# A change to a kernel

A Trainium2 kernel in raw Bass. Each change is traced through the code before it is run; then its result is given, and at the end why.

## The inputs

From the reference program:

~~~python
kernel_name = 'mk_adaln_d2_jaxref_r8_0ae4ef'
~~~

The reference program's inputs, by name, type and shape:

~~~text
L0_attn_x: float32 [4, 1024, 128]
L0_attn_Wxproj: float32 [96, 128]
L0_attn_Wdt: float32 [1, 64]
L0_attn_bdt: float32 [1]
L0_attn_Wxs: float32 [16, 128]
L0_attn_A_log: float32 [1, 16]
L0_attn_Wout: float32 [128, 16]
L0_attn_Dp: float32 [128]
L0_ffn_Wg: float32 [16, 128]
L0_ffn_W1: float32 [16, 128, 128]
L0_ffn_b1: float32 [16, 128]
L0_ffn_W2: float32 [16, 128, 128]
L0_ffn_b2: float32 [16, 128]
L0_ffn_W3: float32 [16, 128, 128]
L0_ffn_b3: float32 [16, 128]
L0_c: float32 [4, 128]
L0_wmod: float32 [128, 768]
L1_attn_Wq: float32 [128, 128]
L1_attn_Wk: float32 [128, 128]
L1_attn_Wv: float32 [128, 128]
L1_attn_Wo: float32 [128, 128]
L1_attn_rel_emb: float32 [32, 16]
L1_ffn_ln1_w: float32 [128]
L1_ffn_ln1_b: float32 [128]
L1_ffn_q_w: float32 [128, 128]
L1_ffn_q_b: float32 [128]
L1_ffn_k_w: float32 [128, 128]
L1_ffn_k_b: float32 [128]
L1_ffn_v_w: float32 [128, 128]
L1_ffn_v_b: float32 [128]
L1_ffn_o_w: float32 [128, 128]
L1_ffn_o_b: float32 [128]
L1_ffn_ln2_w: float32 [128]
L1_ffn_ln2_b: float32 [128]
L1_ffn_router_w: float32 [128, 16]
L1_ffn_fc1_w: float32 [16, 128, 512]
L1_ffn_fc1_b: float32 [16, 512]
L1_ffn_fc2_w: float32 [16, 512, 128]
L1_ffn_fc2_b: float32 [16, 128]
L1_c: float32 [4, 128]
L1_wmod: float32 [128, 768]
~~~

## The kernel

This version passes the check below. Parts that the changes do not touch are left out, as marked.

~~~python
from contextlib import ExitStack
import concourse.bass as bass
from concourse import mybir
F32 = mybir.dt.float32
BF16 = mybir.dt.bfloat16
I32 = mybir.dt.int32
ALU = mybir.AluOpType
ACT = mybir.ActivationFunctionType
AX = mybir.AxisListType
P = 128
B, L, D = 4, 1024, 128
TOK = B * L
NT = TOK // P
TB = L // P
CH = 512
# ... lines 16 to 20 left out
E = 16
H, HD = 16, 8
# ... lines 23 to 29 left out
CAP = 2 * (TOK // E)
KEEP = 1.0 - 0.2
NEG = -1.0e30
C_ID, C_TRI, C_MA, C_MB = 0, 128, 256, 384
C_FIRST, C_SLOT, C_OH = 512, 528, 544
# ... lines 35 to 40 left out
        self.eng, self.sem, self.at, self.base = eng, sem, 0, 0
# ... lines 42 to 49 left out
def load_and_modulate(nc, k, m):
    with ExitStack() as c:
# ... lines 52 to 63 left out
        chain = nc.alloc_semaphore("mod_chain")
# ... lines 65 to 68 left out
        with nc.Block() as block:
# ... lines 70 to 79 left out
            def _(act):
                act.wait_ge(loaded, 5 * 16)
                nc.scalar.activation(cS[:], cT[:], ACT.Silu).then_inc(silu_done, 1)
                for i in range(len(k.row_of)):
                    act.wait_ge(rows_ready, i + 1)
                    nc.scalar.copy(k.row[:, i, :, :].rearrange("p b d -> p (b d)"), k.ps[:, i, :]).then_inc(rows_kept, 1)
# ... lines 86 to 121 left out
        ins = nc.vector.bn_stats(k.stats[:, t, :], src[:, t, :])
# ... lines 123 to 137 left out
def normalise(nc, k, tag, src, dst, scale_of, shift_of, loads, measured=0):
    QT = CH // P
    SLOTS = 4
    with ExitStack() as c:
        def sb(name, shape, dt=F32):
            return c.enter_context(nc.sbuf_tensor(tag + name, shape, dt))
        mean, var, rstd, dif, shift = (sb(n, [P, NT]) for n in ("mean", "var", "rstd", "dif", "shift"))
        xn = sb("xn", [P, SLOTS, QT, D])
        var_ready, sd_ready, chain, rstd_ready, dve_xn, pool_xn, turned, kept = (
            nc.alloc_semaphore(tag + n) for n in ("var_r", "sd", "chain", "rstd", "dve_xn", "pool_xn", "turned", "kept"))
        with nc.Block() as block:
            block.sync(loads)
            @block.vector
            def _(dve):
# ... lines 152 to 156 left out
                for i in range(NCH):
                    if i >= SLOTS:
                        dve.wait_ge(turned, i - SLOTS + 1)
                    for j in range(QT - 1):
                        t = i * QT + j
                        nc.vector.tensor_scalar(xn[:, i % SLOTS, j, :], src[:, t, :], col(mean, t), col(rstd, t),
                                                ALU.subtract, ALU.mult).then_inc(dve_xn, 1)
            @block.gpsimd
            def _(pool):
                pool.wait_ge(rstd_ready, 1)
                for i in range(NCH):
# ... lines 168 to 170 left out
                    nc.gpsimd.tensor_scalar(xn[:, i % SLOTS, QT - 1, :], src[:, t, :], col(mean, t), col(rstd, t),
                                            ALU.subtract, ALU.mult).then_inc(pool_xn, 1)
            @block.scalar
            def _(act):
                act.wait_ge(var_ready, 1)
                nc.scalar.activation(var[:], var[:], ACT.Sqrt).then_inc(sd_ready, 1)
                for i in range(NCH):
                    act.wait_ge(turned, i + 1)
                    b = i * CH // L
                    nc.scalar.activation(dst[:, i * CH:(i + 1) * CH], k.ps[:, i % SLOTS, :], ACT.Identity,
                                         bias=shift_of(b), scale=scale_of(b)).then_inc(kept, 1)
            @block.tensor
            def _(pe):
                for i in range(NCH):
                    if i >= SLOTS:
                        pe.wait_ge(kept, i - SLOTS + 1)
# ... lines 187 to 194 left out
def scan_sublayer(nc, k, m):
    with ExitStack() as c:
        def sb(name, shape, dt=F32):
            return c.enter_context(nc.sbuf_tensor("ss_" + name, shape, dt))
# ... lines 199 to 207 left out
        loaded, dtw, dtw_kept, proj, chain, act_done, y_ready, aready = (
            nc.alloc_semaphore("ss_" + n) for n in
# ... lines 210 to 220 left out
        with nc.Block() as block:
            @block.tensor
            def _(pe):
# ... lines 224 to 226 left out
                for i in range(4):
                    for half in range(2):
                        for b in range(B):
                            w = wdtx[:] if i == 0 else wp[:, i - 1, :]
                            at = b * L + half * CH
# ... lines 232 to 244 left out
            def _(act):
                act.wait_ge(w_ready, 2)
                nc.scalar.activation(aneg[:], col[:, 0:1], ACT.Exp).then_inc(act_done, 1)
# ... lines 248 to 250 left out
                nc.scalar.activation(e1[:], e1[:], ACT.Exp, scale=-1.0).then_inc(act_done, 1)
# ... lines 252 to 254 left out
                nc.scalar.activation(abar[:], z[:], ACT.Exp).then_inc(act_done, 1)
# ... lines 256 to 288 left out
CT = CH // P
def rank(nc, ch, v, n, before, js):
# ... lines 291 to 299 left out
    ch.eng.wait_ge(ch.sem, ch.base + ch.at)
def first_mixture(nc, k, m, by_distance):
    GR, PER, TOPG, TOPK, ROUTE = 4, E // 4, 2, 4, 2.5
    with ExitStack() as c:
        def sb(name, shape, dt=F32):
            return c.enter_context(nc.sbuf_tensor("gm_" + name, shape, dt))
# ... lines 306 to 320 left out
        (gate_in, loaded, logits, sig, chain, w_ready, w_turned, wT_ready, b2_done, y_begun, up, silu, prod, down,
         added, gated_step) = (
            nc.alloc_semaphore("gm_" + n) for n in
# ... lines 324 to 337 left out
        with nc.Block() as block:
            @block.sync
            def _(sp):
                by_distance.spread_out(sp)
                sp.wait_ge(zero_set, 2)
                sp.dma_start(k.rows_in[0:E * CAP, 0:D].rearrange("(p a) d -> p a d", p=P),
                             zero[:, 0:D].unsqueeze(1).broadcast_to([P, E * CAP // P, D])).then_inc(cleared, 16)
                sp.dma_start(k.rows_in[0:E * CAP, D:D + 1].bitcast(I32).rearrange("(p a) b -> p (a b)", p=P), m["unused_rows"],
                             allow_slow_non_contiguous=True).then_inc(cleared, 16)
                sp.dma_start(k.rows_out[0:2 * TOK, :].rearrange("(a p q) d -> p a (q d)", p=P, q=CH // D),
                             zero[:].unsqueeze(1).broadcast_to([P, 2 * TOK // (P * CH // D), CH])).then_inc(cleared, 16)
                for base in range(2):
                    last = 64 * base + ROWS
                    sp.dma_start(k.kop[last:last + 1, :, :, :].rearrange("p g a n -> p (g a) n"),
                                 row1[:].unsqueeze(1).broadcast_to([1, 2 * NG, L])).then_inc(cleared, 16)
                sp.wait_ge(cleared, (3 + 2) * 16)
            @block.tensor
            def _(pe):
                def upper(n, e, chunk):
# ... lines 357 to 359 left out
                    nc.tensor.matmul(k.ps[:, C + e % 2, :], w3[:, e, :], k.hT[:, tok], start=True, stop=True).then_inc(up, 1)
# ... lines 361 to 382 left out
                for bank, tiles in ((O, range(CT)), (G, range(CT, NT))):
                    for t in tiles:
                        ins = nc.tensor.matmul(k.ps[:, bank, t * E:(t + 1) * E], k.hT[:, t * P:(t + 1) * P], wg[:], start=True, stop=True)
                    ins.then_inc(logits, 1)
# ... lines 387 to 406 left out
            def _(act):
# ... lines 408 to 419 left out
                for i, (bank, t0, t1) in enumerate(((O, 0, CT), (G, CT, NT))):
                    act.wait_ge(logits, i + 1)
# ... lines 422 to 439 left out
            def _(dve):
                ch = Chain(dve, chain)
                def route(chunk, step):
                    tiles = bass.ds(chunk * CT, CT)
# ... lines 444 to 463 left out
                    elif step == 13:
# ... lines 465 to 467 left out
                        nc.vector.tensor_copy(w[:, tiles, :], wc[:]).then_inc(w_ready, 1)
# ... lines 469 to 512 left out
            def _(pool):
# ... lines 514 to 516 left out
                with pool.Fori(0, B) as b:
                    with pool.Fori(0, L // CH) as half:
                        chunk = b * (L // CH) + half
                        tiles = bass.ds(chunk * CT, CT)
# ... lines 521 to 523 left out
                        nc.gpsimd.tensor_tensor(gated[:], y[:, tiles, :], gate, ALU.mult).then_inc(gated_step, 1)
                        pool.wait_ge(gated_step, 2 * chunk + 2)
                        nc.gpsimd.tensor_tensor(k.x[:, tiles, :], k.x[:, tiles, :], gated[:], ALU.add).then_inc(gated_step, 1)
def attention_inputs(nc, m, a, c):
    def sb(name, shape):
        return c.enter_context(nc.sbuf_tensor(a.tag + name, shape, F32))
# ... lines 530 to 532 left out
    def loads(sp):
        sp.dma_start(a.w[:], m[a.tag + "w"]).then_inc(a.w_in, 16)
        sp.dma_start(a.bias[:], m[a.tag + "bias"]).then_inc(a.w_in, 16)
        sp.dma_start(a.vb[:], m[a.tag + "vb"].broadcast_to([P, D])).then_inc(a.w_in, 16)
        if a.causal:
            sp.dma_start(a.ob[:].rearrange("p b d -> p (b d)"), m["ca_ob"].broadcast_to([P, D])).then_inc(a.w_in, 16)
    return loads
def projection(nc, k, a):
# ... lines 541 to 549 left out
    part1, rest1, part2, rest2 = (
        [nc.alloc_semaphore(tag + f"{n}{o}") for o in "qk"] for n in ("part1_", "rest1_", "part2_", "rest2_"))
    PER = L // CH
    def part(o, n, i):
        return parts[:, i // PER % 2, o, n, i % PER * CH:(i % PER + 1) * CH]
# ... lines 555 to 585 left out
    def scalar(act):
        act.wait_ge(halved, 2)
        for i in range(NCH + 1):
            for o in range(2):
# ... lines 590 to 595 left out
                if i:
                    s = (i - 1) % SLOTS
                    act.wait_ge(rest1[o], i)
                    nc.scalar.copy(part(o, 1, i - 1), rest[:, s, o, :]).then_inc(part2[o], 1)
        for s in range(2):
            act.wait_ge(stored[s], B // 2 * 6 * 16)
    def gpsimd(pool):
        for i in range(NCH):
            for o in range(2):
                pool.wait_ge(part2[o], i + 1)
                nc.gpsimd.tensor_tensor(part(o, 2, i), rest[:, i % SLOTS, o, :], part(o, 1, i),
                                        ALU.subtract).then_inc(rest2[o], 1)
# ... lines 608 to 611 left out
    def vector(dve):
# ... lines 613 to 617 left out
        for i in range(NCH):
            s = i % SLOTS
            for o in range(2):
# ... lines 621 to 623 left out
                nc.vector.scalar_tensor_tensor(rest[:, s, o, :], k.ps[:, 2 * o + i % 2, :], bias[:, o:o + 1],
                                               part(o, 0, i), ALU.add, ALU.subtract).then_inc(rest1[o], 1)
# ... lines 626 to 628 left out
            row = a.vb[:].rearrange("p (t h d) -> p t h d", t=1, d=HD).broadcast_to([P, 4, H, HD])
            nc.vector.tensor_tensor(out, src, row, ALU.add).then_inc(v_kept, 1)
# ... lines 631 to 633 left out
ROWS = 6 * HD
NLOAD = 12 * 16
def load_operands(sp, k, a, b, g):
    for base in range(2):
        for o in range(2):
            row = 64 * base
            for n in (3, 2, 1):
                start = a.qk[o, g * HG + base, 3 - n if o == 0 else 0, :, bass.ds(b * L, L)]
                rows = bass.AP(start.tensor, start.offset, [[TOK, n * HD], [2 * 3 * HD * TOK, 2], [1, L]])
                slot = (k.qop, k.kop)[o][row:row + n * HD, g, :, :]
                sp.dma_start(slot, rows).then_inc(a.loads[g], 16)
                row += n * HD
def attend(nc, k, m, a):
# ... lines 647 to 655 left out
    NPAIR = HG // 2
    HB = CH // P
    def pieces():
        if not causal:
            order = ([1, 5, 2, 6, 0, 7, 3, 4], [3, 0, 6, 1, 5, 2, 7, 4])
# ... lines 661 to 670 left out
    PIECES = pieces()
    NP_ = len(PIECES)
# ... lines 673 to 676 left out
    first_of = {half: min(n for n in range(NP_) if half_of[n] == half) for half in range(2)}
    def width(n):
        i, q0, q1, at = PIECES[n][1][-1]
        return at + q1 - q0
    def near(n):
        i, q0, q1, at = PIECES[n][1][0]
# ... lines 683 to 687 left out
        for i, q0, q1, at in segs:
# ... lines 689 to 697 left out
        for var, i, s0, s1, at in cuts:
# ... lines 699 to 732 left out
    def plan():
# ... lines 734 to 768 left out
        for s in range(NU * NQ_):
# ... lines 770 to 782 left out
            values = value_cost(vn, pair)
# ... lines 784 to 813 left out
    with ExitStack() as c:
        def sb(name, shape, dt=F32):
            return c.enter_context(nc.sbuf_tensor(tag + name, shape, dt))
        def sem(name):
            return nc.alloc_semaphore(tag + name)
        qop, kop, loads, m_wo = k.qop, k.kop, a.loads, m[a.tag + "wo"]
        top = sb("top", [P, 2, 2, 2, NPAIR, HB])
# ... lines 821 to 860 left out
        with nc.Block() as block:
            @block.sync
            def _(sp):
                first.sync(sp)
                def largest(u, half):
                    b, g = where(u)
                    sp.wait_ge(a_read, turned_at[u, half] + 1)
                    for pair in range(NPAIR):
                        for base in range(2):
                            row, at = 64 * base + ROWS, (base * NPAIR + pair) * HB
                            sp.dma_start(qop[row:row + 1, g, pair, half * CH:(half + 1) * CH],
                                         negm[at:at + HB, half, :]).then_inc(mrow[g][half], 16)
# ... lines 873 to 895 left out
                def early_sums(s):
                    if s == FETCH_STEP:
# ... lines 898 to 900 left out
                        sp.dma_start(wo, m_wo.unsqueeze(1).broadcast_to([P, B, D])).then_inc(wo_in, 16)
# ... lines 902 to 946 left out
            def _(pe):
                first.tensor(pe)
                def top_turn(x):
                    u, half, t = ITEMS[x]
                    b, g = where(u)
                    slot = slot_of(x)
                    if t is None:
# ... lines 954 to 957 left out
                        nc.tensor.transpose(k.ps[0:HG * HB, slot, 0:P], top[:, 0, half, :, :, :].rearrange("p s r i -> p (s r i)"),
                                            k.cst[:, C_ID:C_ID + P]).then_inc(a_filled, 1)
# ... lines 960 to 1020 left out
                def late_turn(kind, b, half):
# ... lines 1022 to 1028 left out
                    elif kind == "back":
                        pe.wait_ge(late_read, place["turn", b, half] + 1)
# ... lines 1031 to 1071 left out
            def _(dve):
                def invert(b):
                    rows = few[0:KEPT if b == B - 1 else P, b, :]
                    dve.wait_ge(few_in[b], 16)
                    nc.vector.reciprocal(rows, rows).then_inc(inverted, 1)
                first.vector(dve)
                for x, (u, half, t) in enumerate(ITEMS):
                    b, g = where(u)
                    slot = slot_of(x)
# ... lines 1081 to 1083 left out
                    if t is None:
# ... lines 1085 to 1087 left out
                        nc.vector.tensor_scalar(negm[:, half, :], k.ps[0:HG * HB, slot, 0:P], -1.0, None, ALU.mult).then_inc(a_read, 1)
                        continue
                    pair, i, k0, k1 = t
                    nc.vector.tensor_reduce(top[:, k0 // CH, half, :, pair, i % HB], k.ps[:, slot:slot + 2, 0:k1 - k0],
                                            AX.X, ALU.max).then_inc(a_read, 1)
# ... lines 1093 to 1104 left out
                def add_rows(b, half):
# ... lines 1106 to 1109 left out
                    rows = a.dst[:, b * TB + half * HB:b * TB + (half + 1) * HB, :]
                    nc.vector.tensor_tensor(rows, rows, bank.rearrange("p (t d) -> p t d", d=D), ALU.add).then_inc(late_read, 1)
                def measure_rows(b, half):
                    dve.wait_ge(late_read, place["join", b, half] + 1)
                    measure(nc, k, a.dst, range(b * TB + half * HB, b * TB + (half + 1) * HB))
                def scale_turned(half):
                    bank = filled(place["turn", B - 1, half]).rearrange("p (n d) -> p n d", d=32)
                    nc.vector.reciprocal(inv[:], bank[:, :, HD]).then_inc(inv_ready, 1)
                    dve.wait_ge(inv_ready, half + 1)
                    nc.vector.tensor_tensor(turned[:], bank[:, :, 0:HD], inv[:].unsqueeze(2).broadcast_to([P, HB * HG, HD]),
# ... lines 1120 to 1145 left out
                else:
                    nc.vector.tensor_tensor(wo, wo, k.row[:, 1, :, :], ALU.mult).then_inc(wo_ready, 1)
# ... lines 1148 to 1170 left out
            def _(act):
# ... lines 1172 to 1180 left out
                for u in range(NU):
                    for t in range(NB_):
# ... lines 1183 to 1191 left out
                        nc.scalar.activation(ring[:, ring_of(u, n) * HG + t % HG, 0:width(n)],
                                             k.ps[:, B_BANK + bank_of(u, t), 0:width(n)], ACT.Exp).then_inc(exped, 1)
                copy_out(NU - 1, 1)
            @block.gpsimd
            def _(pool):
                first.gpsimd(pool)
                def values(u):
                    b, g = where(u)
                    src = a.v[:, b * TB:(b + 1) * TB, g * HG:(g + 1) * HG, :]
                    ins = nc.gpsimd.tensor_copy(vs[:, u % 2, 0, :, :, 0:VA], src)
                    if not causal:
                        for var, f in ((1, a.left), (2, a.right)):
                            by = f[:, g * HG:(g + 1) * HG].unsqueeze(1).unsqueeze(3).broadcast_to([P, TB, HG, VA])
                            ins = nc.gpsimd.tensor_tensor(vs[:, u % 2, var, :, :, 0:VA], src, by, ALU.mult)
                    ins.then_inc(vs_ready, 1)
                def next_values(u):
# ... lines 1208 to 1211 left out
                    values(u + 1)
                def select(u, n):
# ... lines 1214 to 1216 left out
                    for i, q0, q1, at in PIECES[n][1]:
                        if q0 == i * P:
                            w = ring[:, s:s + HG, at:at + P]
# ... lines 1220 to 1222 left out
                def weigh(u, n):
                    i, q0, q1, at = PIECES[n][1][0]
# ... lines 1225 to 1232 left out
                values(0)
                if causal:
                    for b in range(B):
                        rows = a.dst[:, b * TB:(b + 1) * TB, :]
                        nc.gpsimd.tensor_tensor(rows, rows, a.ob[:].broadcast_to([P, TB, D]), ALU.add).then_inc(ob_added, 1)
# ... lines 1238 to 1247 left out
def weight_sums(a, b, rows):
    return bass.AP(a.o.tensor, b * H * VA * L + HD * L, [[VA * L, rows // TB], [P, L // P], [1, P]])
class BiasByDistance:
    def __init__(self, nc, k, c):
        def sb(name, shape):
            return c.enter_context(nc.sbuf_tensor("rb_" + name, shape, F32))
        self.nc, self.k = nc, k
        self.near, self.left, self.right = sb("near", [P, H, NEAR]), sb("left", [P, H]), sb("right", [P, H])
        self.rel, self.top, self.strip = sb("rel", [NBK, H]), sb("top", [H, 1]), sb("strip", [H, STRIP])
        self.rel_in, self.picked, self.top_ready, self.strip_ready, self.strip_out, self.spread = (
            nc.alloc_semaphore("rb_" + n) for n in ("rel_in", "picked", "top", "strip_r", "strip_out", "spread"))
# ... lines 1259 to 1271 left out
    def pick(self, pe, bank):
        pe.wait_ge(self.rel_in, 16)
        self.nc.tensor.matmul(self.k.ps[0:H, bank, :], self.rel[:], self.k.cst[0:NBK, C_OH:C_OH + STRIP],
                              start=True, stop=True).then_inc(self.picked, 1)
    def largest(self, dve, bank):
        dve.wait_ge(self.picked, 1)
        self.nc.vector.tensor_reduce(self.top[:], self.k.ps[0:H, bank, :], AX.X, ALU.max, negate=True).then_inc(self.top_ready, 1)
    def exps(self, act, bank):
        act.wait_ge(self.top_ready, 1)
        self.nc.scalar.activation(self.strip[:], self.k.ps[0:H, bank, :], ACT.Exp, bias=self.top[:]).then_inc(self.strip_ready, 1)
def biased_attention(nc, k, m, by_distance):
# ... lines 1283 to 1285 left out
    with ExitStack() as c0:
        loads = attention_inputs(nc, m, a, c0)
        normalise(nc, k, "n2", k.x, k.hT, lambda b: k.mod[:, 1, CA, b:b + 1], lambda b: k.mod[:, 1, SA, b:b + 1], loads,
                  measured=NT - CT)
        with ExitStack() as c:
            def sb(name, shape, dt=F32):
                return c.enter_context(nc.sbuf_tensor("ba_" + name, shape, dt))
# ... lines 1293 to 1296 left out
def modulate(nc, k, tag, src, dst, row_scale, row_shift, loads):
    with ExitStack() as c:
        def sb(name, shape, dt=F32):
            return c.enter_context(nc.sbuf_tensor(tag + name, shape, dt))
        mean, var, rstd, dif, shift = (sb(n, [P, NT]) for n in ("mean", "var", "rstd", "dif", "shift"))
        var_ready, sd_ready, chain, rstd_ready, dve_plain, scaled, last_scaled = (
            nc.alloc_semaphore(tag + n) for n in ("var_r", "sd", "chain", "rstd", "dve_plain", "scaled", "last_scaled"))
        act_plain = [nc.alloc_semaphore(tag + f"act_plain{b}") for b in range(B)]
        def to_rows(eng, b, op, rows):
            d = dst[:, b * TB:(b + 1) * TB, :]
            return eng.tensor_tensor(d, d, rows[:, b:b + 1, :].broadcast_to([P, TB, D]), op)
        with nc.Block() as block:
            block.sync(loads)
            @block.vector
            def _(dve):
# ... lines 1312 to 1314 left out
                for b in range(B - 1):
                    for t in range(b * TB, b * TB + TB // 2):
                        nc.vector.tensor_scalar(dst[:, t, :], src[:, t, :], col(mean, t), col(rstd, t),
                                                ALU.subtract, ALU.mult).then_inc(dve_plain, 1)
                    dve.wait_ge(dve_plain, (b + 1) * TB // 2)
                    dve.wait_ge(act_plain[b], 1)
                    to_rows(nc.vector, b, ALU.mult, row_scale).then_inc(scaled, 1)
                    dve.wait_ge(scaled, b + 1)
                    to_rows(nc.vector, b, ALU.add, row_shift)
            @block.gpsimd
            def _(pool):
                pool.wait_ge(act_plain[B - 1], 1)
                to_rows(nc.gpsimd, B - 1, ALU.mult, row_scale).then_inc(last_scaled, 1)
                pool.wait_ge(last_scaled, 1)
                to_rows(nc.gpsimd, B - 1, ALU.add, row_shift)
            @block.scalar
            def _(act):
                act.wait_ge(var_ready, 1)
                nc.scalar.activation(var[:], var[:], ACT.Sqrt).then_inc(sd_ready, 1)
                act.wait_ge(rstd_ready, 1)
                for b in (*range(B - 2), B - 1, B - 2):
                    for t in range(b * TB + (0 if b == B - 1 else TB // 2), (b + 1) * TB):
                        ins = nc.scalar.activation(dst[:, t, :], src[:, t, :], ACT.Identity, bias=col(shift, t),
                                                   scale=col(rstd, t))
                    ins.then_inc(act_plain[b], 1)
def route(nc, k, m, r):
    with ExitStack() as c:
        def sb(name, shape, dt=F32):
            return c.enter_context(nc.sbuf_tensor("ro_" + name, shape, dt))
        wr, trash, ids = r.wr, r.trash, r.ids
        mean, var, rstd, dif, shift = (sb(n, [P, NT]) for n in ("mean", "var", "rstd", "dif", "shift"))
        var_ready, sd_ready, rstd_ready, dve_plain, act_plain = (
            nc.alloc_semaphore("ro_" + n) for n in ("var_r", "sd", "rstd", "dve_plain", "act_plain"))
# ... lines 1348 to 1356 stand in the diff
        onesb = sb("onesb", [P, P], BF16)
        loaded = r.route_in
        logits, e_ready, chain, ch_ready, counts, turned, moved = (
            nc.alloc_semaphore("ro_" + n) for n in
            ("logits", "e_ready", "chain", "ch_ready", "counts", "turned", "moved"))
        ex_go, to_ready, ids_set, copied, gated_h = (
            nc.alloc_semaphore("ro_" + n) for n in ("ex_go", "to_ready", "ids_set", "copied", "gated_h"))
        def v(t):
            return t[:].unsqueeze(2).broadcast_to([P, NT, E])
        def const(at):
            return k.cst[:, at:at + E].unsqueeze(1).broadcast_to([P, NT, E])
        def flat(t):
            return t[:].rearrange("p t e -> p (t e)")
        with nc.Block() as block:
            block.sync(r.loads)
            @block.tensor
            def _(pe):
                def turn(i):
                    if i >= 2:
                        pe.wait_ge(moved, i - 1)
                    for j in range(4):
                        t = 4 * i + j
# ... lines 1379 to 1401 stand in the diff
                for i in range(NCH + 1):
                    if i < NCH:
                        for t in range(4 * i + 1, 4 * i + 4, 2):
                            nc.scalar.activation(r.xt[:, 0, t, 0:D], r.hidden[:, t, :], ACT.Identity, bias=col(shift, t),
                                                 scale=col(rstd, t)).then_inc(act_plain, 1)
                    if i:
# ... lines 1408 to 1415 stand in the diff
                    ts = slice(b * TB, (b + 1) * TB)
                    nc.scalar.copy(r.xt[:, 1, ts, 0:D], r.xt[:, 0, ts, 0:D]).then_inc(copied, 1)
            @block.gpsimd
            def _(pool):
                pool.wait_ge(loaded, 48)
# ... lines 1421 to 1433 stand in the diff
                L_, vec = ch.link, nc.vector
                combine(nc, k, ch, mean, var, dif, var_ready)
                scales(nc, dve, ch, var, mean, rstd, shift, sd_ready, rstd_ready)
                for t in range(0, NT, 2):
                    vec.tensor_scalar(r.xt[:, 0, t, 0:D], r.hidden[:, t, :], col(mean, t), col(rstd, t),
                                      ALU.subtract, ALU.mult).then_inc(dve_plain, 1)
                L_(vec.memset(onesb[:], 1.0))
# ... lines 1441 to 1488 stand in the diff
                L_(vec.reciprocal(col2[:], col1[:]))
                L_(vec.tensor_scalar(col2[:], col2[:], KEEP, None, ALU.mult))
                vec.tensor_tensor(r.g[:], r.g[:], col2[:].unsqueeze(1).broadcast_to([P, 2, NT]), ALU.mult)
                dve.wait_ge(act_plain, NT // 2)
                for b in range(B):
                    h = r.hidden[:, b * TB:(b + 1) * TB, :]
                    xs = k.x[:, b * TB:(b + 1) * TB, :]
# ... lines 1496 to 1503 stand in the diff
    sp.dma_start(r.fc1[:, s, :], m["fc1_w"][e]).then_inc(r.first_in[s], 16)
def load_second(sp, m, r, e, s):
    sp.dma_start(r.fc2[:, s, :, :], m["fc2_w"][e]).then_inc(r.second_in[s], 16)
def experts(nc, k, m, r):
    QT, FB = CAP // P, FF // P
    with ExitStack() as c:
        def sb(name, shape, dt=F32):
            return c.enter_context(nc.sbuf_tensor("ex_" + name, shape, dt))
        fc1, fc2, b1, b2 = r.fc1, r.fc2, r.b1, r.b2
        xi = sb("xi", [P, 2, QT, D + 1])
        to = sb("to", [P, E, QT, 1], I32)
        xT = sb("xT", [P, 2, CAP])
        hh = sb("hh", [P, 2, FB, CAP])
        eo = sb("eo", [P, 2, QT, D])
        back = k.qop[:].rearrange("p g a n -> p (g a n)").bitcast(F32).rearrange("p (i n j d) -> p i n j d", i=2, n=4, j=4)
        consts_in = r.consts_in
        turned, xT_ready, up, act_done, down, eo_ready = (
            nc.alloc_semaphore("ex_" + n) for n in
            ("turned", "xT_ready", "up", "act_done", "down", "eo_ready"))
        x_in = [nc.alloc_semaphore(f"ex_x_in{s}") for s in range(2)]
        eo_out = [nc.alloc_semaphore(f"ex_eo_out{s}") for s in range(2)]
        got = [nc.alloc_semaphore(f"ex_got{s}") for s in range(4)]
        first, both, gated, summed, ids_kept, x_stored = (
            nc.alloc_semaphore("ex_" + n) for n in ("first", "both", "gated", "summed", "ids_kept", "x_stored"))
        with nc.Block() as block:
            @block.gpsimd
            def _(pool):
                for e in range(E):
                    pool.wait_ge(eo_ready, e + 1)
                    for q in range(QT):
                        nc.gpsimd.indirect_dma_start(k.rows_out, bass.IndirectOffsetOnAxis(ap=to[:, e, q, :], axis=0),
                                                     eo[:, e % 2, q, :], None).then_inc(eo_out[e % 2], 16)
                for n in range(NCH):
# ... lines 1537 to 1539 left out
                    nc.gpsimd.tensor_tensor(y, y, k.row[:, 2, b:b + 1, :].broadcast_to([P, 4, D]), ALU.mult).then_inc(gated, 1)
            @block.sync
            def _(sp):
                def rows(e, s):
                    sp.dma_start(xi[:, s, :, :], k.rows_in[bass.ds(e * CAP, CAP), :].rearrange("(q p) d -> p q d", p=P)).then_inc(x_in[s], 16)
# ... lines 1545 to 1578 left out
            def _(pe):
                def turn(e, s, n):
# ... lines 1581 to 1583 left out
                    for q in range(QT):
                        ins = nc.tensor.transpose(k.ps[:, s, q * P:(q + 1) * P], xi[:, s, q, 0:D], k.cst[:, C_ID:C_ID + P])
# ... lines 1586 to 1603 left out
                turn(0, 0, 1)
                turn(1, 1, 1)
                upper(0, 0, 1)
                turn(2, 0, 2)
                upper(1, 1, 1)
                lower(0, 0, 1)
                with pe.Fori(1, E // 2 - 1) as i:
                    turn(2 * i + 1, 1, i + 1)
                    upper(2 * i, 0, i + 1)
                    lower(2 * i - 1, 1, i)
                    turn(2 * i + 2, 0, i + 2)
                    upper(2 * i + 1, 1, i + 1)
                    lower(2 * i, 0, i + 1)
                turn(E - 1, 1, E // 2)
# ... lines 1618 to 1644 left out
            def _(dve):
                dve.wait_ge(consts_in, 32)
                def turned_in(e, s, n):
# ... lines 1648 to 1651 left out
                    nc.vector.tensor_copy(to[:, bass.ds(e, 1), :, :].rearrange("p a q b -> p (a q) b"), xi[:, s, :, D:D + 1].bitcast(I32)).then_inc(ids_kept, 1)
                    dve.wait_ge(ids_kept, e + 1)
                    nc.vector.tensor_scalar(xT[:, s, :], k.ps[:, s, :], r.ln2[:, 0:1], r.ln2[:, 1:2], ALU.mult, ALU.add).then_inc(xT_ready, 1)
                def out(e, s, n):
# ... lines 1656 to 1658 left out
                    row = b2[:, bass.ds(e, 1), :].broadcast_to([P, QT, D])
                    nc.vector.tensor_tensor(eo[:, s, :, :], k.ps[:, 6 + s, :].rearrange("p (q d) -> p q d", d=D), row, ALU.add).then_inc(eo_ready, 1)
# ... lines 1661 to 1688 left out
def causal_sublayer(nc, k, m):
# ... lines 1690 to 1692 left out
    with ExitStack() as c:
        def sb(name, shape, dt=F32):
            return c.enter_context(nc.sbuf_tensor("cs_" + name, shape, dt))
# ... lines 1696 to 1704 left out
        modulate(nc, k, "m3", k.x, h, k.row[:, 3], k.row[:, 4], norm_loads)
# ... lines 1706 to 1709 left out
        normalise(nc, k, "n4", h, k.hT, lambda b: ln1[:, 0:1], lambda b: ln1[:, 1:2], attention_loads)
# ... lines 1711 to 1718 left out
        r.to = sb("to", [P, 2, NT], I32)
        r.sent, r.x_plain = nc.alloc_semaphore("cs_sent"), nc.alloc_semaphore("cs_x_plain")
        r.g = sb("g", [P, 2, NT])
        r.wr, r.trash, r.ids = sb("wr", [P, E]), sb("trash", [P, 2, NT]), sb("ids", [P, 2, NT], I32)
# ... lines 1723 to 1726 left out
        def route_loads(sp):
            sp.dma_start(r.wr[:], m["router_w"]).then_inc(r.route_in, 16)
            sp.dma_start(r.trash[:], m["trash_rows"]).then_inc(r.route_in, 16)
            sp.dma_start(r.ids[:], m["result_rows"]).then_inc(r.route_in, 16)
            sp.dma_start(r.b1[:], m["fc1_b"]).then_inc(r.consts_in, 16)
            sp.dma_start(r.b2[:], m["fc2_b"].broadcast_to([P, E, D])).then_inc(r.consts_in, 16)
# ... lines 1733 to 1738 left out
def program(nc, m):
    with ExitStack() as c:
        def sb(name, shape, dt=F32):
            return c.enter_context(nc.sbuf_tensor(name, shape, dt))
        k = Core()
        k.ps = c.enter_context(nc.psum_tensor("ps", [P, 8, CH], F32))
        k.x = sb("x_tok", [P, NT, D])
        k.hT = sb("hT", [P, TOK])
        k.cst = sb("cst", [P, C_W])
        k.cstb = sb("cstb", [P, C_FIRST], BF16)
# ... lines 1749 to 1755 left out
        k.row = sb("row", [P, len(k.row_of), B, D])
# ... lines 1757 to 1780 left out
    for part in range(2):
# ... lines 1782 to 1855 left out
~~~

## The check

Each version is built for the chip and then run in the instruction-level simulator with its race detector on. The run must end, and the outputs must be finite and agree with the reference within bounds. A version can fail by a data race, a semaphore race, a deadlock, NaN or inf, wrong values, a read of memory that it has not written, or a refusal by the build. The simulator fills memory that was never written with NaN and refuses most reads of bytes that still belong to an earlier tile. The race detector takes semaphore waits and drains, with what follows from them, as order. Queue order serves between TensorE's matmuls and transposes, except in the row-tile case below; on another engine it does not order a compute instruction's write after an earlier compute instruction's read, whatever the distance. It also counts as data races, when nothing orders them, two engines on one PSUM bank and 32-partition quadrant, reads included; two matmuls from different row tiles of one tiling mode into one bank and quadrant; and two Pool instructions in which different Q7 cores both read or both write the same 16 partitions, the cores being counted from each operand's start partition. A wait on an engine's compute instruction covers its earlier compute instructions. Most reads of SBUF or PSUM bytes last written under another tensor's name are refused, padding included.

## Change 1, to the kernel above

~~~diff
--- before.py
+++ after.py
@@ -1348,9 +1348,11 @@
         lg, ex, l2, c1, slot, slots = (sb(n, [P, NT, E]) for n in ("lg", "ex", "l2", "c1", "slot", "slots"))
         pick = sb("pick", [P, 2, NT, E])
         pickb = sb("pickb", [P, 2, NT, E], BF16)
-        tot = sb("tot", [P, 2, E, NT])
-        inc = sb("inc", [P, 2, E, NT])
-        keep1 = sb("keep1", [P, E, NT])
+        taken = sb("taken", [P, 2, NT, E])
+        tot, inc, keep1 = (sb(n, [P, E, NT]) for n in ("tot", "inc", "keep1"))
+        totb, incb, keepb = (sb(n, [P, E, TB]) for n in ("totb", "incb", "keepb"))
+        before = sb("before", [P, 1, E])
+        LOGITS = (2, 7)
         col1, col2 = (sb(n, [P, NT]) for n in ("col1", "col2"))
         kept = sb("kept", [P, 2, NT])
         row = sb("row", [P, 2, NT])
@@ -1379,23 +1381,36 @@
                         pe.wait_ge((dve_plain, act_plain)[t % 2], t // 2 + 1)
                         ins = nc.tensor.transpose(k.ps[:, i % 2, j * P:(j + 1) * P], r.xt[:, 0, t, 0:D], k.cst[:, C_ID:C_ID + P])
                     ins.then_inc(turned, 1)
+                def count(i, b):
+                    pe.wait_ge(ch_ready, b + 1 if i == 0 else B + 1)
+                    ts = slice(b * TB, (b + 1) * TB) if i == 0 else slice(0, NT)
+                    cols = slice(ts.start * E, ts.stop * E)
+                    one = pickb[:, i, ts, :].rearrange("p t e -> p (t e)")
+                    nc.tensor.matmul(k.ps[:, 3 + i, cols], k.cstb[:, C_TRI:C_TRI + P], one, start=True, stop=True)
+                    nc.tensor.matmul(k.ps[:, 5 + i, cols], onesb[:], one, start=True, stop=True).then_inc(counts, 1)
                 turn(0)
                 pe.wait_ge(loaded, 48)
                 for i in range(NCH):
                     if i + 1 < NCH:
                         turn(i + 1)
                     pe.wait_ge(moved, i + 1)
+                    if i >= 4 and i % 2 == 0:
+                        pe.wait_ge(ex_go, i // 2 - 1)
                     for t in range(4 * i, 4 * i + 4):
-                        ins = nc.tensor.matmul(k.ps[:, 2, t * E:(t + 1) * E], k.hT[:, t * P:(t + 1) * P], wr[:], start=True, stop=True)
-                ins.then_inc(logits, 1)
-                for i in range(2):
-                    pe.wait_ge(ch_ready, i + 1)
-                    one = pickb[:, i, :, :].rearrange("p t e -> p (t e)")
-                    nc.tensor.matmul(k.ps[:, 3 + i, :], k.cstb[:, C_TRI:C_TRI + P], one, start=True, stop=True)
-                    ins = nc.tensor.matmul(k.ps[:, 5 + i, :], onesb[:], one, start=True, stop=True)
-                    ins.then_inc(counts, 1)
+                        ins = nc.tensor.matmul(k.ps[:, LOGITS[i // 2 % 2], t * E:(t + 1) * E], k.hT[:, t * P:(t + 1) * P], wr[:],
+                                               start=True, stop=True)
+                    ins.then_inc(logits, 1)
+                    if i in (3, 6):
+                        count(0, i // 3 - 1)
+                count(0, 2)
+                count(0, 3)
+                count(1, 0)
             @block.scalar
             def _(act):
+                def exps(b):
+                    ts = slice(b * TB, (b + 1) * TB)
+                    act.wait_ge(ex_go, b + 1)
+                    nc.scalar.activation(ex[:, ts, :], lg[:, ts, :], ACT.Exp).then_inc(e_ready, 1)
                 act.wait_ge(var_ready, 1)
                 nc.scalar.activation(var[:], var[:], ACT.Sqrt).then_inc(sd_ready, 1)
                 act.wait_ge(rstd_ready, 1)
@@ -1408,8 +1423,10 @@
                         act.wait_ge(turned, i)
                         nc.scalar.activation(k.hT[:, (i - 1) * CH:i * CH], k.ps[:, (i - 1) % 2, :], ACT.Identity,
                                              bias=r.ln2[:, 1:2], scale=r.ln2[:, 0:1]).then_inc(moved, 1)
-                act.wait_ge(ex_go, 1)
-                nc.scalar.activation(ex[:], lg[:], ACT.Exp).then_inc(e_ready, 1)
+                    if i in (3, 7):
+                        exps(i // 4)
+                exps(2)
+                exps(3)
                 act.wait_ge(dve_plain, NT // 2)
                 act.wait_ge(act_plain, NT // 2)
                 for b in range(B):
@@ -1421,13 +1438,14 @@
                 for i in range(2):
                     nc.gpsimd.tensor_copy(r.xt[:, i, :, D:D + 1].bitcast(I32), ids[:, i, :].unsqueeze(2)).then_inc(ids_set, 1)
                 pool.wait_ge(ids_set, 2)
-                pool.wait_ge(to_ready, 1)
-                pool.wait_ge(dve_plain, NT // 2)
-                pool.wait_ge(act_plain, NT // 2)
-                send_copies(nc, k, r, 0)
-                pool.wait_ge(to_ready, 2)
+                for b in range(B):
+                    pool.wait_ge(to_ready, b + 1)
+                    pool.wait_ge(dve_plain, (b + 1) * TB // 2)
+                    pool.wait_ge(act_plain, (b + 1) * TB // 2)
+                    send_copies(nc, k, r, 0, range(b * TB, (b + 1) * TB))
+                pool.wait_ge(to_ready, B + 1)
                 pool.wait_ge(copied, B)
-                send_copies(nc, k, r, 1)
+                send_copies(nc, k, r, 1, range(NT))
             @block.vector
             def _(dve):
                 ch = Chain(dve, chain)
@@ -1441,48 +1459,68 @@
                 L_(vec.tensor_copy(slots[:], const(C_SLOT)))
                 L_(vec.memset(keep1[:], 1.0))
                 L_(vec.memset(keep1[:, :, 0:1], 0.0))
+                L_(vec.memset(keepb[:], 1.0))
+                L_(vec.memset(keepb[:, :, 0:1], 0.0))
                 dve.wait_ge(loaded, 48)
-                dve.wait_ge(logits, 1)
-                raw = k.ps[:, 2, :].rearrange("p (t e) -> p t e", e=E)
-                L_(vec.tensor_reduce(col1[:], raw, AX.X, ALU.max))
-                vec.tensor_tensor(lg[:], raw, v(col1), ALU.subtract).then_inc(ex_go, 1)
-                dve.wait_ge(e_ready, 1)
-                L_(vec.tensor_reduce(col1[:], ex[:], AX.X, ALU.add))
-                L_(vec.reciprocal(col1[:], col1[:]))
-                L_(vec.tensor_tensor(ex[:], ex[:], v(col1), ALU.mult))
-                def first_of(values, i):
-                    L_(vec.tensor_reduce(col1[:], values, AX.X, ALU.max))
-                    L_(vec.tensor_tensor(c1[:], values, v(col1), ALU.is_equal))
-                    L_(vec.tensor_tensor(c1[:], c1[:], const(C_FIRST), ALU.mult))
-                    L_(vec.tensor_reduce(col1[:], c1[:], AX.X, ALU.max))
-                    L_(vec.tensor_tensor(pick[:, i, :, :], c1[:], v(col1), ALU.is_equal))
-                first_of(ex[:], 0)
-                vec.tensor_copy(pickb[:, 0, :, :], pick[:, 0, :, :]).then_inc(ch_ready, 1)
+                def part(t, ts):
+                    return t[:, ts, :]
+                def wide(t, ts):
+                    return t[:, ts].unsqueeze(2).broadcast_to([P, ts.stop - ts.start, E])
+                def line(t):
+                    return t.rearrange("p t e -> p (t e)")
+                def first_of(values, i, ts):
+                    top, one = col1[:, ts], part(c1, ts)
+                    order = k.cst[:, C_FIRST:C_FIRST + E].unsqueeze(1).broadcast_to([P, ts.stop - ts.start, E])
+                    L_(vec.tensor_reduce(top, values, AX.X, ALU.max))
+                    L_(vec.tensor_tensor(one, values, wide(col1, ts), ALU.is_equal))
+                    L_(vec.tensor_tensor(one, one, order, ALU.mult))
+                    L_(vec.tensor_reduce(top, one, AX.X, ALU.max))
+                    L_(vec.tensor_tensor(pick[:, i, ts, :], one, wide(col1, ts), ALU.is_equal))
+                    vec.tensor_copy(pickb[:, i, ts, :], pick[:, i, ts, :]).then_inc(ch_ready, 1)
+                def places(i, ts, turn, tot, inc, keep, carry):
+                    n = ts.stop - ts.start
+                    one, sel, at = part(c1, ts), taken[:, i, ts, :], part(slot, ts)
+                    dve.wait_ge(counts, turn)
+                    L_(vec.tensor_copy(tot, k.ps[:, 5 + i, ts.start * E:ts.stop * E].rearrange("p (t e) -> p e t", e=E)))
+                    L_(vec.tensor_tensor_scan(inc.rearrange("p e t -> p (e t)"), keep.rearrange("p e t -> p (e t)"),
+                                              tot.rearrange("p e t -> p (e t)"), 0.0, ALU.mult, ALU.add))
+                    L_(vec.tensor_tensor(one, inc.rearrange("p e t -> p t e"), tot.rearrange("p e t -> p t e"), ALU.subtract))
+                    L_(vec.tensor_tensor(one, one, k.ps[:, 3 + i, ts.start * E:ts.stop * E].rearrange("p (t e) -> p t e", e=E), ALU.add))
+                    if carry:
+                        L_(vec.tensor_tensor(one, one, before[:].broadcast_to([P, n, E]), ALU.add))
+                    L_(vec.scalar_tensor_tensor(line(sel), line(one), float(CAP) + 1.0, line(pick[:, i, ts, :]), ALU.is_lt, ALU.mult))
+                    L_(vec.scalar_tensor_tensor(line(at), line(one), -1.0, line(part(slots, ts)), ALU.add, ALU.add))
+                    L_(vec.tensor_tensor(at, at, sel, ALU.mult))
+                    L_(vec.tensor_reduce(row[:, i, ts], at, AX.X, ALU.add))
+                    L_(vec.tensor_reduce(kept[:, i, ts], sel, AX.X, ALU.add))
+                    L_(vec.tensor_scalar(kept[:, i, ts], kept[:, i, ts], -1.0, 1.0, ALU.mult, ALU.add))
+                    L_(vec.tensor_tensor(kept[:, i, ts], kept[:, i, ts], trash[:, i, ts], ALU.mult))
+                    L_(vec.tensor_tensor(row[:, i, ts], row[:, i, ts], kept[:, i, ts], ALU.add))
+                    vec.tensor_copy(r.to[:, i, ts], row[:, i, ts]).then_inc(to_ready, 1)
+                every = slice(0, NT)
+                for b in range(B):
+                    ts = slice(b * TB, (b + 1) * TB)
+                    dve.wait_ge(logits, 2 * (b + 1))
+                    raw = k.ps[:, LOGITS[b % 2], b * TB * E:(b + 1) * TB * E].rearrange("p (t e) -> p t e", e=E)
+                    L_(vec.tensor_reduce(col1[:, ts], raw, AX.X, ALU.max))
+                    vec.tensor_tensor(part(lg, ts), raw, wide(col1, ts), ALU.subtract).then_inc(ex_go, 1)
+                    dve.wait_ge(e_ready, b + 1)
+                    L_(vec.tensor_reduce(col1[:, ts], part(ex, ts), AX.X, ALU.add))
+                    L_(vec.reciprocal(col1[:, ts], col1[:, ts]))
+                    L_(vec.tensor_tensor(part(ex, ts), part(ex, ts), wide(col1, ts), ALU.mult))
+                    first_of(part(ex, ts), 0, ts)
+                    places(0, ts, b + 1, totb[:], incb[:], keepb[:], b > 0)
+                    ends = incb[:, :, TB - 1:TB].rearrange("p e a -> p a e")
+                    if b:
+                        L_(vec.tensor_tensor(before[:], before[:], ends, ALU.add))
+                    else:
+                        L_(vec.tensor_copy(before[:], ends))
+                dve.wait_ge(ex_go, B)
+                L_(vec.scalar_tensor_tensor(flat(l2), line(pick[:, 0, :, :]), NEG, flat(lg), ALU.mult, ALU.add))
+                first_of(l2[:], 1, every)
+                places(1, every, B + 1, tot[:], inc[:], keep1[:], True)
                 for i in range(2):
-                    if i:
-                        L_(vec.scalar_tensor_tensor(l2[:].rearrange("p t e -> p (t e)"), pick[:, 0, :, :].rearrange("p t e -> p (t e)"),
-                                                    NEG, lg[:].rearrange("p t e -> p (t e)"), ALU.mult, ALU.add))
-                        first_of(l2[:], 1)
-                        vec.tensor_copy(pickb[:, 1, :, :], pick[:, 1, :, :]).then_inc(ch_ready, 1)
-                    dve.wait_ge(counts, i + 1)
-                    L_(vec.tensor_copy(tot[:, i, :, :], k.ps[:, 5 + i, :].rearrange("p (t e) -> p e t", e=E)))
-                    L_(vec.tensor_tensor_scan(inc[:, i, :, :].rearrange("p e t -> p (e t)"), keep1[:].rearrange("p e t -> p (e t)"),
-                                              tot[:, i, :, :].rearrange("p e t -> p (e t)"), 0.0, ALU.mult, ALU.add))
-                    L_(vec.tensor_tensor(c1[:], inc[:, i, :, :].rearrange("p e t -> p t e"), tot[:, i, :, :].rearrange("p e t -> p t e"), ALU.subtract))
-                    L_(vec.tensor_tensor(c1[:], c1[:], k.ps[:, 3 + i, :].rearrange("p (t e) -> p t e", e=E), ALU.add))
-                    if i:
-                        L_(vec.tensor_tensor(c1[:], c1[:], inc[:, 0, :, NT - 1:NT].rearrange("p e a -> p a e").broadcast_to([P, NT, E]), ALU.add))
-                    L_(vec.scalar_tensor_tensor(flat(l2), flat(c1), float(CAP) + 1.0, pick[:, i, :, :].rearrange("p t e -> p (t e)"),
-                                                ALU.is_lt, ALU.mult))
-                    L_(vec.scalar_tensor_tensor(flat(slot), flat(c1), -1.0, flat(slots), ALU.add, ALU.add))
-                    L_(vec.tensor_tensor(slot[:], slot[:], l2[:], ALU.mult))
-                    L_(vec.tensor_reduce(row[:, i, :], slot[:], AX.X, ALU.add))
-                    L_(vec.tensor_reduce(kept[:, i, :], l2[:], AX.X, ALU.add))
-                    L_(vec.tensor_scalar(kept[:, i, :], kept[:, i, :], -1.0, 1.0, ALU.mult, ALU.add))
-                    L_(vec.tensor_tensor(kept[:, i, :], kept[:, i, :], trash[:, i, :], ALU.mult))
-                    L_(vec.tensor_tensor(row[:, i, :], row[:, i, :], kept[:, i, :], ALU.add))
-                    vec.tensor_copy(r.to[:, i, :], row[:, i, :]).then_inc(to_ready, 1)
-                    L_(vec.tensor_tensor(slot[:], ex[:], l2[:], ALU.mult))
+                    L_(vec.tensor_tensor(slot[:], ex[:], taken[:, i, :, :], ALU.mult))
                     L_(vec.tensor_reduce(r.g[:, i, :], slot[:], AX.X, ALU.add))
                 L_(vec.tensor_tensor(col1[:], r.g[:, 0, :], r.g[:, 1, :], ALU.add))
                 L_(vec.tensor_scalar(col1[:], col1[:], 1.1920929e-07, None, ALU.max))
@@ -1496,8 +1534,8 @@
                     vec.tensor_tensor(h, h, k.row[:, 2, b:b + 1, :].broadcast_to([P, TB, D]), ALU.mult).then_inc(gated_h, 1)
                     dve.wait_ge(gated_h, b + 1)
                     vec.tensor_tensor(xs, xs, h, ALU.add).then_inc(r.x_plain, 1)
-def send_copies(nc, k, r, i):
-    for t in range(NT):
+def send_copies(nc, k, r, i, tiles):
+    for t in tiles:
         nc.gpsimd.indirect_dma_start(k.rows_in, bass.IndirectOffsetOnAxis(ap=r.to[:, i, t:t + 1], axis=0),
                                      r.xt[:, i, t, :], None).then_inc(r.sent, 16)
 def load_first(sp, m, r, e, s):
~~~

### Trace

1. Hunks in order.
 - Buffers: `tot` and `inc` become [P,E,NT], as `keep1` already was. New are `taken` [P,2,NT,E], `totb`/`incb`/`keepb` [P,E,TB], `before` [P,1,E], and `LOGITS = (2, 7)`.
 - PE: logits alternate between banks 2 and 7 with a wait on `ex_go`. `logits` is raised per chunk. `count(i, b)` writes banks 3+i and 5+i.
 - ACT: one Exp becomes four `exps(b)`, at loop trips 3 and 7 and after the loop.
 - Pool: `send_copies` runs per batch for choice 0, then whole for choice 1.
 - DVE: softmax, first choice and slot places run per batch, carried by `before`. The second choice runs whole, and gates are computed at the end.
 - `send_copies` gains `tiles`.

2. Sizes. NT = 32, TB = 8, E = 16, CH = 512. NCH's line is left out, but 4 tiles per chunk over 32 tiles gives 8. One batch is two chunks, and 128 logit columns. Old `tot`+`inc`+`keep1` took 4096+4096+2048 = 10240 bytes per partition. The new set takes 4096+6144+1536+64 = 11840. Growth is 1600 bytes, and the total cannot be formed from the printed lines.

3. Do the logits banks collide? `LOGITS[i // 2 % 2]` gives i=0,1 bank 2; i=2,3 bank 7; i=4,5 bank 2; i=6,7 bank 7. DVE reads `LOGITS[b % 2]` at columns 128b..128b+127 after `logits >= 2(b+1)`.
 - b=0: bank 2 is read after value 2. PE may then be in i=2,3 on bank 7.
 - i=4 waits `ex_go >= 1`. That is raised by the subtract, the last DVE read of batch 0's logits, and its linked reduce is earlier on the same engine.
 - i=6 waits `ex_go >= 2`, so batch 1's read of bank 7 is over.
 - Batch 2 reads bank 2 after 6, and PE writes it no more. Batch 3 reads bank 7 after 8, with no later writer.
 Odd i inherits the wait of the even i before it. Every pair is ordered.

4. Count banks. `count(0,b)` writes columns 128b.. of banks 3 and 5, and DVE reads the same banks in `places(0, ts, b + 1, ...)`. Could `count(0,1)` write while DVE still reads batch 0? It waits `ch_ready >= 2`. That is raised in `first_of` of batch 1, which DVE issues after all of `places` for batch 0, and a wait on an engine's compute instruction covers its earlier compute instructions. The same holds for 3 and 4. `count(1,0)` waits 5 and uses banks 4 and 6, 512 fp32 columns each, exactly one bank as the Trainium skill's PSUM page allows. `counts` rides on the second matmul; MATMULs complete in program order, so bank 3 is covered too. All have `start=True` and nothing accumulates, so clearing a whole bank's written-bits keeps older columns' data, as that page states.

5. Deadlock, followed by hand.
 - PE i=0, 1 need `moved` 1 and 2, made by ACT trips 1 and 2. That gives `logits` = 2.
 - DVE batch 0 raises `ex_go` = 1. ACT trip 3 makes `moved` 3, then `exps(0)` gets `ex_go` 1 and gives `e_ready` 1. DVE raises `ch_ready` 1.
 - PE i=3: `turn(4)` needs the odd tiles 17 and 19, from ACT trip 4, which lies after `exps(0)`. That Exp depends only on `logits` 2, already given at i=1. Then `moved` 4 comes from trip 4, which needs `turned` 4, that is turn(3), issued at PE i=2. `count(0,0)` finds `ch_ready` 1, so `counts` = 1.
 - DVE finishes places 0. `logits` 4 is present, so `ex_go` = 2.
 - PE i=4, 5 need `moved` 5, 6, met by ACT trips 5 and 6, and `ex_go` 1, already given by DVE batch 0.
 - PE i=6: `turn(7)` needs trip 7's plain tiles, which come before that trip's waits. `moved` 7 needs turn(6), issued at i=5. ACT trip 7 then does `exps(1)` on `ex_go` 2, which does not depend on i=6. `count(0,1)` needs `ch_ready` 2, which needs `e_ready` 2: given.
 - PE i=7: `moved` 8 from ACT trip 8, `turned` 8 from turn(7). `logits` = 8.
 - The rest: `count(0,2)` needs `ch_ready` 3, from `logits` 6 and `exps(2)` after the ACT loop. `count(0,3)` and `count(1,0)` follow likewise.
 DVE never waits on Pool in this block's printed code. No cycle.

6. DVE hazards on its own queue. The body of `Chain.link` is left out; `L_` is used for every dependent pair and read as increment and wait. Unlinked in the added lines are the `lg` subtract, the `pickb` copy and the `r.to` copy.
 - The subtract reads `col1[:, ts]`, later overwritten by the sum. `dve.wait_ge(e_ready, b + 1)` follows ACT's wait on `ex_go`, so the read is over.
 - The `pickb` copy reads `pick`, which is not written again in those tiles.
 - The `r.to` copy reads `row[:, i, ts]`, and other batches write other `ts`.
 - `totb`, `incb` and `before` are reused per batch, but all their readers are linked, `ends` included.
 No open write-after-read remains.

7. Are first reads written? `before` is read only with `carry`, which is `b > 0`, and batch 0 copies `ends` into it. `keepb` has both memsets linked. `taken[:, i]` is filled for i=0 over four batches and i=1 once, before the gates. `ex` and `lg` are filled in all four parts before `l2` and the gates. `slots` covers all tiles before slicing.

8. Values. In batch b, scan minus `tot` is the exclusive prefix over the batch's tiles; `keepb` is 0 at t=0 and resets each expert. Adding the triangular count and `before` (batches < b) gives the global position. After b=3, `before` is the whole first-choice count per expert, what `inc[:, 0, :, NT-1]` held. `places(1, every, ..., True)` adds it. `l2` is built from `pick[:, 0]` and `lg`, no longer reused as the selection; the gates use `ex` times `taken`, as the old `l2` did. Do shapes match? [P,8,16] throughout; `line` flattens contiguous slices to 128; `ends` is [P,1,16], matching `before`.

9. Pool. Batch b waits `to_ready >= b+1`, then `dve_plain` and `act_plain` at 4(b+1). DVE marks tiles 0,2,4,6 first and ACT 1,3,5,7, so 4 covers tiles 0 to 7, and 16 covers tile 31. Column D is set before, by `ids_set` 2. Choice 1 waits `to_ready` 5 and `copied` 4. ACT's copies only read `xt[:, 0]`, as do the DMAs. `r.sent` still gets 64 increments of 16.

10. Legality. The scan and selects have SBUF operands; the bank-3 add has one PSUM input. All operands start at partition 0. Pool touches no PSUM. The old single `logits`, `to_ready` 2 and `e_ready` 1 waits are all replaced.

11. Weighing: the riskiest access is the write of bank 2 by i=4 against batch 0's reads. `pe.wait_ge(ex_go, i // 2 - 1)` closes it. No fault was found; the residue is the unseen space total and the unseen `Chain`. Forecast: it should pass.

Verdict before the run: it passes the check (chance of passing: 90 in 100).

### Result

The version passed the check. It also gave the right result on a Trainium2 chip.

## Why change 1 passed

A near version failed with a data race:

~~~text
PsumBankConflict: PSUM bank conflict (core 0): DVE READ(ps) and the earlier PE WRITE(ps) both use PSUM bank 2, partitions 0-31, and nothing orders them: the earlier instruction is PE instruction #9852 and engine DVE is only synchronized with PE instructions through #9844.
Prior Instruction I-23566 :  PE Matmult out=[dt.float32@ps_set+1200:[[4096, 128], [1, 16]]] in=[dt.float32@cs_wr_set:[[16, 128], [1, 16]], dt.float32@hT_set+1408:[[4096, 128], [1, 128]]] start_tensor_calc=True stop_tensor_calc=True tile_size=(128, 128) tile_position=(0, 0)  update:S[ro_logits]++1
[cut]
~~~

From that version to this one:

~~~diff
--- before.py
+++ after.py
@@ -1353,4 +1353,5 @@
         totb, incb, keepb = (sb(n, [P, E, TB]) for n in ("totb", "incb", "keepb"))
         before = sb("before", [P, 1, E])
+        LOGITS = (2, 7)
         col1, col2 = (sb(n, [P, NT]) for n in ("col1", "col2"))
         kept = sb("kept", [P, 2, NT])
@@ -1394,6 +1395,9 @@
                         turn(i + 1)
                     pe.wait_ge(moved, i + 1)
+                    if i >= 4 and i % 2 == 0:
+                        pe.wait_ge(ex_go, i // 2 - 1)
                     for t in range(4 * i, 4 * i + 4):
-                        ins = nc.tensor.matmul(k.ps[:, 2, t * E:(t + 1) * E], k.hT[:, t * P:(t + 1) * P], wr[:], start=True, stop=True)
+                        ins = nc.tensor.matmul(k.ps[:, LOGITS[i // 2 % 2], t * E:(t + 1) * E], k.hT[:, t * P:(t + 1) * P], wr[:],
+                                               start=True, stop=True)
                     ins.then_inc(logits, 1)
                     if i in (3, 6):
@@ -1498,5 +1502,5 @@
                     ts = slice(b * TB, (b + 1) * TB)
                     dve.wait_ge(logits, 2 * (b + 1))
-                    raw = k.ps[:, 2, b * TB * E:(b + 1) * TB * E].rearrange("p (t e) -> p t e", e=E)
+                    raw = k.ps[:, LOGITS[b % 2], b * TB * E:(b + 1) * TB * E].rearrange("p (t e) -> p t e", e=E)
                     L_(vec.tensor_reduce(col1[:, ts], raw, AX.X, ALU.max))
                     vec.tensor_tensor(part(lg, ts), raw, wide(col1, ts), ALU.subtract).then_inc(ex_go, 1)
~~~

The easiest place to break is the logits bank. DVE starts batch 0 at `logits` 2, while PE goes straight on to the matmuls of i=2.

The near version wrote every chunk to bank 2. Its message names a PE write at `ps_set+1200`. Element 1200 lies 176 past bank 2's start at 1024, and 176/16 is tile 11, the last matmul of i=2; the input `hT_set+1408` is 11·128 and agrees. DVE was synchronized only through #9844, eight PE instructions before #9852. These are likely four transposes of `turn(3)` and four matmuls, which makes #9844 the end of i=1. The message does not name the DVE read; it is likely batch 0's reduce or subtract.

The columns differ, but the deciding rule, in the message and on the Trainium skill's PSUM page, goes by bank and 32-partition quadrant.

Here `LOGITS[i // 2 % 2]` sends i=2,3 to bank 7 while batch 0 is read from bank 2. Reuse is closed by `pe.wait_ge(ex_go, i // 2 - 1)`: i=4 waits for 1, i=6 for 2, each raised by the subtract that last reads that bank. Banks 0, 1 and 3 to 6 serve transposes and counts, so bank 7 is otherwise unused in this block's printed code.

The trace in hindsight. The forecast was right. Step 3 decided it: it follows both banks and the `ex_go` waits.

Three side claims are false. Step 6: "`L_` is used for every dependent pair"; the `lg` subtract and the later `l2` instruction that reads `lg` are ordered by `dve.wait_ge(ex_go, B)`. Step 8: "[P,8,16] throughout"; choice 1 works on [P,32,16], so `line` gives 512 columns there, and `totb` and `incb` are [P,16,8]. Step 7: "`before` is read only with `carry`, which is `b > 0`"; choice 1 passes `True` for `carry`, and the update `L_(vec.tensor_tensor(before[:], before[:], ends, ALU.add))` reads it too, though all these reads follow batch 0's copy into it.

Step 6 rested on the left-out body of `Chain`, and step 2 could not form the space total. The pass settles both for this build and the simulator's check. The chip run gave the right result.

To carry over. When a whole-block matmul result is split into batches read while later batches are still being written, check PSUM by bank and quadrant rather than by columns: consecutive batches on the same partitions need different banks unless a wait orders the later write after the earlier reads, as the `ch_ready` wait does for the counts here, and each reuse of a bank needs an order, such as a wait, that covers its last reader.
